# GAT and graph-convolution block: second-layer bias folded into the feature evacuation on VectorE, new guards on the shared PSUM bank pH, and new stage lags and order on all five engines

A Trainium2 kernel in raw Bass, reviewed for correctness before it was run.

## The reference

~~~python
import numpy as np
import jax
import jax.numpy as jnp
def _softmax(x, axis=-1):
    return jax.nn.softmax(x, axis=axis)
def _gelu(x):
    return jax.nn.gelu(x, approximate=True)
def _silu(x):
    return jax.nn.silu(x)
def _sigmoid(x):
    return jax.nn.sigmoid(x)
def _layernorm(x, axis=-1, eps=1e-05):
    m = jnp.mean(x, axis=axis, keepdims=True)
    v = jnp.var(x, axis=axis, keepdims=True)
    return (x - m) / jnp.sqrt(v + eps)
def _scatter_add(tgt, idx, src, axis=0):
    return tgt.at[idx].add(src)
def _segment_sum(src, seg, n):
    return jax.ops.segment_sum(src, seg, n)
kernel_name = 'mk_adj_preln_d2_adj_r2_21fa0e'
def setup_inputs(seed: int=0):
    np.random.seed(seed)
    _w = jnp.asarray
    def _rec_inputs():
        import jax
        import jax.numpy as jnp
        _gk = jax.random.key(seed)
        x = -1.394e-06 + 0.9999 * jax.random.normal(jax.random.fold_in(_gk, 1), (64, 128, 256), jnp.float32)
        _a = jax.random.bernoulli(jax.random.fold_in(_gk, 2), 0.015625, (64, 128, 128))
        adj = _a.astype(jnp.int32)
        return (x, adj)
    x, adj = _rec_inputs()
    def _L0_gnn_setup():
        import jax, jax.numpy as jnp
        import numpy as np
        NEG_INF = -1000000000.0
        NEG_SLOPE = 0.2
        def gat_layer(x, mask, W, a_src, a_dst, bias, concat):
            B, N, _ = x.shape
            H, F = a_src.shape
            xl = (x @ W).reshape(B, N, H, F)
            asrc = jnp.einsum('bnhf,hf->bnh', xl, a_src)
            adst = jnp.einsum('bnhf,hf->bnh', xl, a_dst)
            e = jax.nn.leaky_relu(asrc[:, :, None, :] + adst[:, None, :, :], NEG_SLOPE)
            e = jnp.where(mask[..., None], e, NEG_INF)
            attn = jax.nn.softmax(e, axis=1)
            out = jnp.einsum('bsdh,bshf->bdhf', attn, xl)
            if concat:
                out = out.reshape(B, N, H * F)
            else:
                out = out.mean(axis=2)
            return out + bias
        key = jax.random.key(seed)
        ks = jax.random.split(key, 10)
        B, N, Din, Fh, H, Dout = (8, 512, 256, 128, 4, 256)
        s = 0.05
        return {'adj': jax.random.randint(ks[0], (B, N, N), 0, 2, dtype=jnp.int32), 'x': jax.random.normal(ks[1], (B, N, Din), dtype=jnp.float32), 'W1': jax.random.normal(ks[2], (Din, H * Fh), dtype=jnp.float32) * s, 'att_src1': jax.random.normal(ks[3], (H, Fh), dtype=jnp.float32) * s, 'att_dst1': jax.random.normal(ks[4], (H, Fh), dtype=jnp.float32) * s, 'b1': jax.random.normal(ks[5], (H * Fh,), dtype=jnp.float32) * s, 'W2': jax.random.normal(ks[6], (H * Fh, Dout), dtype=jnp.float32) * s, 'att_src2': jax.random.normal(ks[7], (1, Dout), dtype=jnp.float32) * s, 'att_dst2': jax.random.normal(ks[8], (1, Dout), dtype=jnp.float32) * s, 'b2': jax.random.normal(ks[9], (Dout,), dtype=jnp.float32) * s}
    _L0_gnn_all = _L0_gnn_setup()
    _L0_gnn_in = {k: v for k, v in _L0_gnn_all.items() if k in ('W1', 'att_src1', 'att_dst1', 'b1', 'W2', 'att_src2', 'att_dst2', 'b2')}
    del _L0_gnn_all
    def _L1_gnn_setup():
        import jax, jax.numpy as jnp
        import numpy as np
        B, N, D = (32, 128, 256)
        DIR = 2
        NUM_LABELS = 16
        key = jax.random.key(seed)
        k1, k2, k3, k4 = jax.random.split(key, 4)
        feature = jax.random.normal(k1, (B, N, D), dtype=jnp.float32)
        graph = jax.random.randint(k2, (B, N, N), 0, NUM_LABELS, dtype=jnp.int64)
        weights = jax.random.normal(k3, (DIR, D, D), dtype=jnp.float32) * (1.0 / np.sqrt(D))
        stdv = 1.0 / np.sqrt(D)
        bias = jax.random.uniform(k4, (NUM_LABELS, D), dtype=jnp.float32, minval=-stdv, maxval=stdv)
        return {'feature': feature, 'graph': graph, 'weights': weights, 'bias': bias}
    _L1_gnn_all = _L1_gnn_setup()
    _L1_gnn_in = {k: v for k, v in _L1_gnn_all.items() if k in ('weights', 'bias')}
    del _L1_gnn_all
    return {'x': x, 'adj': adj, 'L0_gnn_W1': _L0_gnn_in['W1'], 'L0_gnn_att_src1': _L0_gnn_in['att_src1'], 'L0_gnn_att_dst1': _L0_gnn_in['att_dst1'], 'L0_gnn_b1': _L0_gnn_in['b1'], 'L0_gnn_W2': _L0_gnn_in['W2'], 'L0_gnn_att_src2': _L0_gnn_in['att_src2'], 'L0_gnn_att_dst2': _L0_gnn_in['att_dst2'], 'L0_gnn_b2': _L0_gnn_in['b2'], 'L1_gnn_weights': _L1_gnn_in['weights'], 'L1_gnn_bias': _L1_gnn_in['bias']}
def reference(x, adj, L0_gnn_W1, L0_gnn_att_src1, L0_gnn_att_dst1, L0_gnn_b1, L0_gnn_W2, L0_gnn_att_src2, L0_gnn_att_dst2, L0_gnn_b2, L1_gnn_weights, L1_gnn_bias):
    import jax
    import jax.numpy as jnp
    def _L0_gnn_ref(adj, x, W1, att_src1, att_dst1, b1, W2, att_src2, att_dst2, b2):
        import jax, jax.numpy as jnp
        import numpy as np
        NEG_INF = -1000000000.0
        NEG_SLOPE = 0.2
        def gat_layer(x, mask, W, a_src, a_dst, bias, concat):
            B, N, _ = x.shape
            H, F = a_src.shape
            xl = (x @ W).reshape(B, N, H, F)
            asrc = jnp.einsum('bnhf,hf->bnh', xl, a_src)
            adst = jnp.einsum('bnhf,hf->bnh', xl, a_dst)
            e = jax.nn.leaky_relu(asrc[:, :, None, :] + adst[:, None, :, :], NEG_SLOPE)
            e = jnp.where(mask[..., None], e, NEG_INF)
            attn = jax.nn.softmax(e, axis=1)
            out = jnp.einsum('bsdh,bshf->bdhf', attn, xl)
            if concat:
                out = out.reshape(B, N, H * F)
            else:
                out = out.mean(axis=2)
            return out + bias
        B, N, _ = adj.shape
        mask = (adj > 0) | jnp.eye(N, dtype=bool)[None]
        h = jax.nn.elu(gat_layer(x, mask, W1, att_src1, att_dst1, b1, concat=True))
        h = gat_layer(h, mask, W2, att_src2, att_dst2, b2, concat=False)
        return h
    def _L1_gnn_ref(feature, graph, weights, bias):
        import jax, jax.numpy as jnp
        import numpy as np
        B, N, D = (32, 128, 256)
        DIR = 2
        NUM_LABELS = 16
        out = feature + jnp.einsum('bni,doi->bno', feature, weights)
        out = out + jnp.take(bias, graph, axis=0).sum(axis=2)
        return out
    h = jnp.maximum(_layernorm(x, axis=-1), 0.0)
    x = x + _L0_gnn_ref(adj, h, L0_gnn_W1, L0_gnn_att_src1, L0_gnn_att_dst1, L0_gnn_b1, L0_gnn_W2, L0_gnn_att_src2, L0_gnn_att_dst2, L0_gnn_b2)
    h = jnp.maximum(_layernorm(x, axis=-1), 0.0)
    x = x + _L1_gnn_ref(h, adj, L1_gnn_weights, L1_gnn_bias)
    return x
_drawn_inputs = setup_inputs
def setup_inputs(seed=0):
    import zlib
    import numpy as np
    out = dict(_drawn_inputs(seed))
    spreads = {}
    factors = {'L0_gnn_att_src1': 7.131,
     'L0_gnn_att_dst1': 28.811,
     'L0_gnn_b1': 3.056,
     'L0_gnn_att_src2': 7.971,
     'L0_gnn_att_dst2': 36.413,
     'L0_gnn_b2': 2.821}
    for name, (base, spread) in spreads.items():
        noise = np.random.default_rng([zlib.crc32(name.encode()), seed]).standard_normal(out[name].shape)
        drawn = base * np.exp(spread * noise) if base else spread * noise
        out[name] = jnp.asarray(drawn.astype(out[name].dtype))
    for name, factor in factors.items():
        out[name] = (out[name] * factor).astype(out[name].dtype)
    return out
~~~

## The kernel before

This version passed the check below.

Parts that the change does not touch are left out, as marked.

~~~python
import concourse.bass as bass
from concourse import mybir
from contextlib import ExitStack
def gat_graphconv_block(
    nc: bass.Bass,
    x: bass.AP,
    adj: bass.AP,
    W1: bass.AP,
    att_src1: bass.AP,
    att_dst1: bass.AP,
    b1: bass.AP,
    W2: bass.AP,
    att_src2: bass.AP,
    att_dst2: bass.AP,
    b2: bass.AP,
    W3: bass.AP,
    label_bias: bass.AP,
    out: bass.AP,
):
    F32 = mybir.dt.float32
    F32R = mybir.dt.float32r
    BF16 = mybir.dt.bfloat16
    I32 = mybir.dt.int32
    ALU = mybir.AluOpType
    ACT = mybir.ActivationFunctionType
    AX = mybir.AxisListType
    G, N, D = x.shape
    LABELS = label_bias.shape[0]
    H, FH = att_src1.shape
    HF = H * FH
    KD = D // 128
    KH = HF // 128
    C2 = D + 2
    SLOPE = 0.2
    EPS = 1e-5
    NEG = -float(2 ** 32)
    LO = 32
    ROWS = LO + 8
    ROWS1 = 32
    ONES = 64
    CW = 72
    TURN = 4
    AHEAD = 8
# ... lines 44 to 68 left out
    with ExitStack() as ctx:
        def sb(name, shape, dt=F32):
            return ctx.enter_context(nc.sbuf_tensor(name, shape, dt))
        def pb(name, shape):
            return ctx.enter_context(nc.psum_tensor(name, shape, F32))
        def sem(name):
            return ctx.enter_context(nc.semaphore(name))
# ... lines 76 to 185 left out
        s_src2 = [sem(f"src2_dma{j}") for j in range(2)]
        s_w1dma, s_w2dma, s_w3dma, s_labdma, s_labrow = (sem(n) for n in ("w1dma", "w2dma", "w3dma", "labdma", "labrow"))
        s_ident, s_consts, s_prep, s_w3T, s_w3ready, s_w1ready, s_w2ready = (
            sem(n) for n in ("ident", "consts", "prep", "w3T", "w3ready", "w1ready", "w2ready"))
        s_one = sem("one_row")
        s_rowsdma, s_spread, s_b1 = sem("rowsdma"), sem("rows_spread"), sem("b1_known")
        s_w1hi, s_w1lo, s_w2hi, s_w2lo = (sem(n) for n in ("w1hi", "w1lo", "w2hi", "w2lo"))
        s_w2sum, s_less = sem("w2_summed"), sem("excess_known")
        s_bn1, s_mv1, s_rs1a, s_rs1, s_hn = (sem(n) for n in ("bn1_done", "mv1_done", "rs1a", "rs1", "hn_done"))
        s_n0, s_mask, s_xb = sem("n0_done"), sem("mask_done"), sem("x_biased")
        s_T0, s_hThi, s_hTlo = sem("T0"), sem("hThi"), sem("hTlo")
        s_xl1, s_lo1, s_xlsb = sem("xl1"), sem("rows1_low"), sem("xl_sb")
        s_R1, s_rows1, s_z1, s_sc1, s_L1, s_max1, s_exp1, s_rsum1, s_P1 = (
            sem(n) for n in ("R1", "rows1_sb", "z1", "scaled1", "leaky1", "max1", "exp1", "rsum1_done", "P1_done"))
        s_PT, s_PT1, s_attn1, s_E, s_elu_a, s_h1, s_h1hi, s_h1lo = (
            sem(n) for n in ("PT", "PT1_sb", "attn1", "elu_exp", "elu_a", "h1_done", "h1hi", "h1lo"))
        s_xl2, s_ab2hi, s_n0col, s_ab2, s_xl2sb = sem("xl2"), sem("ab2hi"), sem("n0col"), sem("ab2_done"), sem("xl2_sb")
        s_R2, s_rows2, s_z2, s_sc2, s_L2, s_max2, s_exp2, s_rsum2, s_P2 = (
            sem(n) for n in ("R2", "rows2_sb", "z2", "scaled2", "leaky2", "max2", "exp2", "rsum2_done", "P2_done"))
# ... lines 205 to 211 left out
        FIX = LABELS
        STORES = 16 * (G // 2)
        def of_graph(tile, g, width, graphs=1):
            return tile[:, bass.ds(g * width, graphs * width)]
        def landed(g, p):
# ... lines 217 to 220 left out
        def _(sp):
            def load(g, p):
                if p % 2:
                    return
                if after(g, 4):
                    sp.wait_ge(s_n0, g - 2)
                    sp.wait_ge(s_bn1, g - 2)
                sp.dma_start(of_graph(x_all, g, D, 2).rearrange("n (g c) -> n g c", g=2),
                             x_v[:, bass.ds(g, 2), :]).then_inc(s_x[p // 2], 16)
                sp.dma_start(of_graph(adj_all, g, N, 2).rearrange("n (g c) -> n g c", g=2),
                             adj_v[:, bass.ds(g, 2), :]).then_inc(s_adj[p // 2], 16)
            def spread_src1(g, p):
                sp.wait_ge(s_lo1, g + 1)
                sp.dma_start(rhs1[p][ONES:ONES + 3, :, :].bitcast(F32),
                             lhs1[p][LO - 2 * H:LO + H, :].bitcast(F32)).then_inc(s_src1[p % 2], 16)
            def spread_src2(g, p):
                sp.wait_ge(s_rows2, g + 1)
                sp.dma_start(rhs2[p][ONES:ONES + 2, :].bitcast(F32), lhs2[p][2:4, :].bitcast(F32)).then_inc(s_src2[p % 2], 16)
            def store(g, p):
                if p % 2 == 0:
                    return
                sp.wait_ge(s_out, g + 1)
                sp.dma_start(out_v[:, bass.ds(g - 1, 2), :],
                             of_graph(x_all, g - 1, D, 2).rearrange("n (g c) -> n g c", g=2)).then_inc(s_stored, 16)
            pipeline(sp, [(store, 8), (load, -6), (spread_src1, -1), (spread_src2, 2)])
            sp.wait_ge(s_label, 1)
            largest = sp.value_load(top_int[0:1, 0:1], min_val=0, max_val=LABELS - 1)
            sp.wait_ge(s_stored, STORES)
            with sp.If(largest > 1):
                sp.dma_start(bias_bc[:, :, :], label_bias.unsqueeze(0).broadcast_to([128, LABELS, D])).then_inc(s_biasdma, 16)
                with sp.Fori(0, G) as g:
                    sp.wait_ge(s_fixed, FIX * (g + 1))
                    sp.dma_start(out_v[:, bass.ds(g, 1), :],
                                 of_graph(x_all, g, D).rearrange("n (g c) -> n g c", g=1)).then_inc(s_restored, 16)
                sp.wait_ge(s_restored, 16 * G)
        @block.gpsimd
        def _(pool):
# ... lines 258 to 264 left out
            pool.affine_select(out=off_diag[:, :], in_=off_diag[:, :], compare_op=ALU.not_equal, fill=0.0,
                               base=0, pattern=[[-1, 128]], channel_multiplier=1).then_inc(s_ident, 1)
            def inverse_std1(g, p):
                if p % 2:
                    return
                pool.wait_ge(s_mv1, g + 2)
                if after(g, 4):
                    pool.wait_ge(s_hn, g - 2)
                pool.tensor_tensor(ve1[:, p:p + 2], mv1[:, p:p + 2, 1], eps_col[:, :], ALU.add).then_inc(s_rs1a, 2)
                pool.wait_ge(s_rs1a, g + 2)
                pool.tensor_tensor(rstd1[:, p:p + 2], ve1[:, p:p + 2], minus_half[:, :], ALU.pow).then_inc(s_rs1, 2)
            def split_h1(g, p):
                pool.wait_ge(s_h1hi, g + 1)
                if after(g, 2):
                    pool.wait_ge(s_xl2, g - 1)
                pool.tensor_tensor(h1_lo[p][:, :, :].rearrange("p a b -> p (a b)"), h1[p][:, :],
                                   h1_hi[p][:, :, :].rearrange("p a b -> p (a b)").bitcast(F32),
                                   ALU.subtract).then_inc(s_h1lo, 1)
            def inverse_std2(g, p):
                pool.wait_ge(s_mv2, g + 1)
                if after(g, 2):
                    pool.wait_ge(s_h2n, g - 1)
                pool.tensor_tensor(ve2[p][:, :], mv2[p][:, 1:2], eps_col[:, 0:1], ALU.add).then_inc(s_rs2a, 1)
                pool.wait_ge(s_rs2a, g + 1)
                pool.tensor_tensor(rstd2[p][:, :], ve2[p][:, :], minus_half[:, 0:1], ALU.pow).then_inc(s_rs2, 1)
            def normalise1(g, p):
                pool.wait_ge(s_rsum1, g + 1)
                if after(g, 2):
                    pool.wait_ge(s_PT, g - 1)
                pool.tensor_tensor(P1[p][:, :, :], L1[p][:, :, :],
                                   rsum1[p][:, :].unsqueeze(2).broadcast_to([128, H, 128]), ALU.mult).then_inc(s_P1, 1)
            def low_h(g, p):
                pool.wait_ge(s_hThi, g + 1)
                if after(g, 2):
                    pool.wait_ge(s_xl1, g - 1)
                pool.tensor_tensor(hT_lo[p][:, :, :], hT_f[p][:, :, :], hT_hi[p][:, :, :].bitcast(F32),
                                   ALU.subtract).then_inc(s_hTlo, 1)
            def low_h2(g, p):
                pool.wait_ge(s_h2hi, g + 1)
                if after(g, 2):
                    pool.wait_ge(s_fin, g - 1)
                pool.tensor_tensor(h2T_lo[p][:, :, :], h2T_f[p][:, :, :], h2T_hi[p][:, :, :].bitcast(F32),
                                   ALU.subtract).then_inc(s_h2lo, 1)
            def mask_off_diagonal(g, p):
                if p % 2:
                    return
                pool.wait_ge(s_ident, 6)
                pool.wait_ge(s_n0, g + 2)
                pair = of_graph(mask_all, g, N, 2).rearrange("p (g d) -> p g d", g=2)
                pool.tensor_tensor(pair, pair, off_diag[:, :].unsqueeze(1).broadcast_to([128, 2, 128]),
                                   ALU.mult).then_inc(s_mask, 2)
            def add_bias2(g, p):
                if first(g):
                    pool.wait_ge(s_less, 1)
                pool.wait_ge(s_hn, g + 1)
                pool.tensor_tensor(of_graph(x_all, g, D), of_graph(x_all, g, D), b2_bc[:, :], ALU.add).then_inc(s_xb, 1)
            def low_w1(g, p):
                if not first(g):
                    return
                pool.wait_ge(s_w1hi, 1)
                pool.tensor_tensor(w1_lo[:, :, :], w1_f[:, :, :], w1_hi[:, :, :].bitcast(F32), ALU.subtract).then_inc(s_w1lo, 1)
            def low_w2(g, p):
                if not first(g):
                    return
                pool.wait_ge(s_w2hi, 1)
                pool.tensor_tensor(w2_lo[:, :, 0:D], w2_f[:, :, :], w2_hi[:, :, 0:D].bitcast(F32),
                                   ALU.subtract).then_inc(s_w2lo, 1)
            pipeline(pool, [(add_bias2, 2), (low_h, -2), (inverse_std2, 4), (inverse_std1, -3), (mask_off_diagonal, -2), (low_h2, 5),
                            (normalise1, 0), (split_h1, 1), (low_w1, -3), (low_w2, 0)])
        @block.scalar
        def _(act):
            act.dma_start(w1_f[:, :, :], W1.rearrange("(k p) n -> p k n", p=128)).then_inc(s_w1dma, 16)
            for j, a in enumerate((att_src1, att_dst1)):
                act.dma_start(rows_in[:, j, :], a.rearrange("h f -> (h f)").unsqueeze(0)).then_inc(s_rowsdma, 16)
            act.dma_start(rows_in[:, 2, :], b1.unsqueeze(0)).then_inc(s_rowsdma, 16)
            act.dma_start(w2_f[:, :, :], W2.rearrange("(k p) n -> p k n", p=128)).then_inc(s_w2dma, 16)
            for j, a in enumerate((att_src2, att_dst2)):
                act.dma_start(att2_bc[:, j, :], a.broadcast_to([128, D])).then_inc(s_w2dma, 16)
            act.dma_start(b2_bc[:, :], b2.unsqueeze(0).broadcast_to([128, D])).then_inc(s_w2dma, 16)
            for j in range(2):
                act.dma_start(w3_f[:, j, :, :], W3[j].rearrange("(k o) i -> o k i", o=128)).then_inc(s_w3dma, 16)
            act.dma_start(lab[:, :, :], label_bias[0:2, :].unsqueeze(0)).then_inc(s_labdma, 16)
            def place_label_rows(g, p):
                if not first(g):
                    return
                act.wait_ge(s_consts, 1)
                act.wait_ge(s_w3ready, 2)
                for j in range(2):
                    act.dma_start(label_rows[LO * j:LO * j + 2, :].bitcast(F32),
                                  lab_parts[:, 2 * j:2 * j + 2, :].bitcast(F32)).then_inc(s_labrow, 16)
            def no_edges(g, p):
                if p % 2 == 0:
                    act.wait_ge(s_adj[p // 2], landed(g, p))
                act.activation(of_graph(mask_all, g, N), of_graph(adj_all, g, N), ACT.Relu, bias=1.0, scale=-1.0,
                               accum_out=of_graph(n0_all, g, 1)).then_inc(s_n0, 1)
            def relu_h(g, p):
                act.wait_ge(s_T0, g + 1)
                if after(g, 2):
# ... lines 363 to 365 left out
                act.activation(hT_f[p][:, :, :], psum, ACT.Relu)
                act.activation(hT_hi[p][:, :, :], psum, ACT.Relu).then_inc(s_hThi, 1)
            def score_rows1(g, p):
                act.wait_ge(s_R1, g + 1)
                if after(g, 2):
                    act.wait_ge(s_z1, g - 1)
                act.activation(lhs1[p][0:ROWS1, :], pH[0:ROWS1, 0:128], ACT.Copy).then_inc(s_rows1, 1)
            def scaled1(g, p):
                act.wait_ge(s_z1, g + 1)
                if after(g, 2):
                    act.wait_ge(s_P1, g - 1)
                act.activation(L1[p][:, :, :].rearrange("p h s -> p (h s)"), pZ[:, :], ACT.Copy, scale=SLOPE).then_inc(s_sc1, 1)
            def exp1(g, p):
                act.wait_ge(s_max1, g + 1)
                for h in range(H):
                    last = act.activation(L1[p][:, h, :], L1[p][:, h, :], ACT.Exp, bias=nmax1[p][:, h:h + 1],
                                          accum_out=sum1[p][:, h:h + 1])
                last.then_inc(s_exp1, 1)
            def copy_PT1(g, p):
                act.wait_ge(s_PT, g + 1)
                if after(g, 2):
                    act.wait_ge(s_attn1, g - 1)
                act.activation(PT1[p][:, :, :].rearrange("p h s -> p (h s)"), pA[:, :], ACT.Copy).then_inc(s_PT1, 1)
            def elu_exp(g, p):
                if first(g):
                    act.wait_ge(s_consts, 1)
# ... lines 392 to 394 left out
                act.activation(elu_e[p][:, :], pA[:, :], ACT.Exp, bias=minus_one).then_inc(s_E, 1)
            def score_rows2(g, p):
                act.wait_ge(s_R2, g + 1)
                if after(g, 4):
                    act.wait_ge(s_fin, g - 3)
                act.activation(lhs2[p][0:ROWS, :], pC[p][0:ROWS, 0:128], ACT.Copy).then_inc(s_rows2, 1)
            def scaled2(g, p):
                act.wait_ge(s_z2, g + 1)
                if after(g, 2):
                    act.wait_ge(s_P2, g - 1)
                act.activation(L2[p][:, :], pC[p][:, 0:128], ACT.Copy, scale=SLOPE).then_inc(s_sc2, 1)
            def exp2(g, p):
                act.wait_ge(s_max2, g + 1)
                act.activation(L2[p][:, :], L2[p][:, :], ACT.Exp, bias=nmax2[p][:, :],
                               accum_out=sum2[p][:, :]).then_inc(s_exp2, 1)
            def copy_PT2(g, p):
                act.wait_ge(s_P2T, g + 1)
                if after(g, 2):
                    act.wait_ge(s_attn2, g - 1)
                act.activation(PT2[p][:, :], pC[p][:, 0:128], ACT.Copy).then_inc(s_PT2, 1)
            def relu_h2(g, p):
                act.wait_ge(s_T2, g + 1)
                if after(g, 2):
                    act.wait_ge(s_h2lo, g - 1)
                    act.wait_ge(s_fin, g - 1)
                psum = pH[:, 0:D].rearrange("p (k n) -> p k n", k=KD)
                act.activation(h2T_f[p][:, :, :], psum, ACT.Relu)
                act.activation(h2T_hi[p][:, :, :], psum, ACT.Relu).then_inc(s_h2hi, 1)
            def high_h1(g, p):
                act.wait_ge(s_h1, g + 1)
                if after(g, 2):
                    act.wait_ge(s_xl2, g - 1)
                act.activation(h1_hi[p][:, :, :].rearrange("p a b -> p (a b)"), h1[p][:, :], ACT.Copy).then_inc(s_h1hi, 1)
            def features2(g, p):
                act.wait_ge(s_ab2, g + 1)
                if after(g, 2):
                    act.wait_ge(s_attn2, g - 1)
                act.activation(xl2[p][:, :], pY[:, 0:D], ACT.Copy).then_inc(s_xl2sb, 1)
            def copy_b1(g, p):
                if not first(g):
                    return
                act.wait_ge(s_spread, 3)
                act.activation(b1_bc[:, :], pY[:, :], ACT.Identity, bias=1.0).then_inc(s_b1, 1)
            def high_w1(g, p):
                if not first(g):
                    return
                act.wait_ge(s_w1dma, 16)
                act.activation(w1_hi[:, :, :], w1_f[:, :, :], ACT.Copy).then_inc(s_w1hi, 1)
            def high_w2(g, p):
                if not first(g):
                    return
                act.wait_ge(s_w2dma, 64)
                act.activation(w2_hi[:, :, 0:D], w2_f[:, :, :], ACT.Copy).then_inc(s_w2hi, 1)
            pipeline(act, [(scaled2, 4), (exp1, 1), (exp2, 4), (high_w1, -3), (high_w2, 0), (elu_exp, 2), (score_rows2, 3), (copy_b1, -1),
                           (score_rows1, -1), (scaled1, 0), (high_h1, 2), (no_edges, -5), (copy_PT2, 4), (relu_h2, 5),
                           (features2, 3), (copy_PT1, 1), (relu_h, -2), (place_label_rows, 3)])
        @block.vector
        def _(dve):
            prep = [0]
            def link(ins):
                prep[0] += 1
                ins.then_inc(s_prep, 1)
                dve.wait_ge(s_prep, prep[0])
            for p in range(2):
                dve.memset(ab2[p][:, :].bitcast(F32), 0.0)
# ... lines 460 to 480 left out
            dve.tensor_copy(ident_bf[:, 0:1], ident[:, 0:1]).then_inc(s_consts, 1)
            def weigh_w1_src(g, p):
                if not first(g):
                    return
# ... lines 485 to 488 left out
                dve.tensor_reduce(w1_scores[:, 0, :], w1_att[:, 0, :].rearrange("p (m f) -> p m f", f=FH), AX.X, ALU.add)
            def weigh_w1_dst(g, p):
                if not first(g):
                    return
# ... lines 493 to 503 left out
                dve.tensor_tensor(w1_att_cols[:, :, 0, 2 * H:3 * H], cols[:, :, 1, :], high[:, :, 1, :].bitcast(F32),
                                  ALU.subtract).then_inc(s_w1ready, 1)
            def weigh_w2_src(g, p):
                if not first(g):
                    return
# ... lines 509 to 511 left out
                dve.tensor_reduce(w2_scores[:, 0, :], w2_att[:, 0, :].rearrange("p (k n) -> p k n", k=KH), AX.X, ALU.add)
            def weigh_w2_dst(g, p):
                if not first(g):
                    return
# ... lines 516 to 520 left out
                dve.tensor_tensor(w2_lo[:, :, D:C2], scores, w2_hi[:, :, D:C2].bitcast(F32), ALU.subtract).then_inc(s_w2ready, 1)
            def take_off_excess(g, p):
                if not first(g):
                    return
# ... lines 525 to 581 left out
            def largest_labels(g, p):
                if p % 2 == 0:
                    return
                dve.wait_ge(s_n0, g + 1)
                dve.tensor_reduce(of_graph(top_label, (g - 1) // 2, 1), of_graph(adj_all, g - 1, N, 2),
                                  AX.X, ALU.max).then_inc(s_top, 1)
            def largest_of_rows(g, p):
                if not isinstance(g, int) or g != G - 1:
                    return
                dve.wait_ge(s_top, G // 2)
                dve.tensor_reduce(top[:, :], top_label[:, :], AX.X, ALU.max).then_inc(s_top, 1)
            def largest_label(g, p):
                if not isinstance(g, int) or g != G - 1:
                    return
                dve.wait_ge(s_toprow, 1)
                link(dve.tensor_reduce(top_row[:, :], pX[0:1, 0:128], AX.X, ALU.max))
                dve.tensor_copy(top_int[:, :], top_row[:, :]).then_inc(s_label, 1)
            def layer_norm1(g, p):
                dve.wait_ge(s_rs1, g + 1)
                if after(g, 2):
                    dve.wait_ge(s_T0, g - 1)
                dve.scalar_tensor_tensor(hn[p][:, :], of_graph(x_all, g, D), mv1[:, p, 0:1],
                                         rstd1[:, p:p + 1].broadcast_to([128, D]), ALU.subtract, ALU.mult).then_inc(s_hn, 1)
            def layer_norm2(g, p):
                dve.wait_ge(s_rs2, g + 1)
                if after(g, 2):
                    dve.wait_ge(s_T2, g - 1)
                dve.scalar_tensor_tensor(h2n[p][:, :], of_graph(x_all, g, D), mv2[p][:, 0:1],
                                         rstd2[p][:, :].broadcast_to([128, D]), ALU.subtract, ALU.mult).then_inc(s_h2n, 1)
            def low_rows1(g, p):
                dve.wait_ge(s_rows1, g + 1)
                dve.tensor_tensor(lhs1[p][LO:LO + ROWS1, :], pH[0:ROWS1, 0:128], lhs1[p][0:ROWS1, :].bitcast(F32),
                                  ALU.subtract).then_inc(s_lo1, 1)
            def features1(g, p):
                dve.wait_ge(s_xl1, g + 1)
                if after(g, 2):
                    dve.wait_ge(s_attn1, g - 1)
                if first(g):
                    dve.wait_ge(s_b1, 1)
                dve.tensor_tensor(xl[p][:, :], pX[:, :], b1_bc[:, :], ALU.add).then_inc(s_xlsb, 1)
            def leaky1(g, p):
                dve.wait_ge(s_sc1, g + 1)
                dve.tensor_tensor(L1[p][:, :, :].rearrange("p h s -> p (h s)"), pZ[:, :],
                                  L1[p][:, :, :].rearrange("p h s -> p (h s)"), ALU.max).then_inc(s_L1, 1)
            def max1(g, p):
                dve.wait_ge(s_L1, g + 1)
                dve.tensor_reduce(nmax1[p][:, :], L1[p][:, :, :], AX.X, ALU.max, negate=True).then_inc(s_max1, 1)
            def recip1(g, p):
                dve.wait_ge(s_exp1, g + 1)
                dve.reciprocal(rsum1[p][:, :], sum1[p][:, :]).then_inc(s_rsum1, 1)
            def elu_max(g, p):
                dve.wait_ge(s_E, g + 1)
                if after(g, 2):
                    dve.wait_ge(s_h1lo, g - 1)
                dve.scalar_tensor_tensor(h1[p][:, :], elu_e[p][:, :], 1.0, pA[:, :], ALU.min, ALU.max).then_inc(s_h1, 1)
            def high_scores2(g, p):
                dve.wait_ge(s_xl2, g + 1)
                if after(g, 2):
                    dve.wait_ge(s_R2, g - 1)
                dve.tensor_copy(ab2[p][:, 2:LO + 3:LO], pY[:, D:C2]).then_inc(s_ab2hi, 1)
            def zero_counts(g, p):
                dve.wait_ge(s_n0, g + 1)
                if after(g, 2):
                    dve.wait_ge(s_R2, g - 1)
                dve.tensor_copy(ab2[p][:, 1:LO + 2:LO], of_graph(n0_all, g, 1).broadcast_to([128, 2])).then_inc(s_n0col, 1)
            def low_scores2(g, p):
                dve.wait_ge(s_ab2hi, g + 1)
                dve.tensor_tensor(ab2[p][:, 3:LO + 4:LO], pY[:, D:C2], ab2[p][:, 2:LO + 3:LO].bitcast(F32),
                                  ALU.subtract).then_inc(s_ab2, 1)
            def leaky2(g, p):
                dve.wait_ge(s_sc2, g + 1)
                dve.tensor_tensor(L2[p][:, :], pC[p][:, 0:128], L2[p][:, :], ALU.max).then_inc(s_L2, 1)
            def max2(g, p):
                dve.wait_ge(s_L2, g + 1)
                dve.tensor_reduce(nmax2[p][:, :], L2[p][:, :], AX.X, ALU.max, negate=True).then_inc(s_max2, 1)
            def recip2(g, p):
                dve.wait_ge(s_exp2, g + 1)
                dve.reciprocal(rsum2[p][:, :], sum2[p][:, :]).then_inc(s_rsum2, 1)
            def normalise2(g, p):
                dve.wait_ge(s_rsum2, g + 1)
                if after(g, 2):
                    dve.wait_ge(s_P2T, g - 1)
                dve.tensor_tensor(P2[p][:, :], L2[p][:, :], rsum2[p][:, :].broadcast_to([128, 128]), ALU.mult).then_inc(s_P2, 1)
            def residual1(g, p):
                dve.wait_ge(s_attn2, g + 1)
                dve.wait_ge(s_xb, g + 1)
                dve.tensor_tensor(of_graph(x_all, g, D), pC[p][:, 0:D], of_graph(x_all, g, D), ALU.add).then_inc(s_x2, 1)
            def stats2(g, p):
                dve.wait_ge(s_ident, 6)
                dve.wait_ge(s_x2, g + 1)
                dve.bn_stats(bn2[p][:, :], of_graph(x_all, g, D)).then_inc(s_bn2, 1)
            def aggregate2(g, p):
                dve.wait_ge(s_ident, 6)
                dve.wait_ge(s_bn2, g + 1)
                dve.bn_aggr(mv2[p][:, :], bn2[p][:, :]).then_inc(s_mv2, 1)
            def residual2(g, p):
                dve.wait_ge(s_fin, g + 1)
                dve.wait_ge(s_h2n, g + 1)
                dve.tensor_tensor(of_graph(x_all, g, D), pF[:, 0:D], of_graph(x_all, g, D), ALU.add).then_inc(s_out, 1)
            pipeline(dve, [(weigh_w2_dst, 0), (max2, 4), (high_scores2, 3), (zero_counts, 3), (take_off_excess, 2), (low_scores2, 3),
                           (weigh_w1_src, -2), (features1, 1), (layer_norm2, 5), (sum_w3, 1), (recip2, 4), (recip1, 1),
                           (elu_max, 2), (normalise2, 4), (low_rows1, -1), (layer_norm1, -2), (release1, -4), (leaky1, 0),
                           (aggregate1, -4), (residual2, 7), (max1, 0), (residual1, 4), (weigh_w1_dst, -2),
                           (largest_labels, 3), (split_w3, 3), (weigh_w2_src, -2), (stats2, 4), (release2, 4),
                           (label_terms, 2), (stats1, -5), (aggregate2, 4), (leaky2, 3), (largest_of_rows, 3),
                           (largest_label, 6)])
            dve.wait_ge(s_label, 1)
            labelled = dve.value_load(top_int[0:1, 0:1], min_val=0, max_val=LABELS - 1)
            with dve.If(labelled > 1):
                for j in range(LABELS - 2):
                    link(dve.memset(label_no[:, j:j + 1], float(j + 2)))
                dve.wait_ge(s_biasdma, 16)
                dve.tensor_tensor(bias_bc[:, 2:, :], bias_bc[:, 2:, :],
                                  bias_bc[:, 1:2, :].broadcast_to([128, LABELS - 2, D]), ALU.subtract).then_inc(s_diff, 1)
                dve.wait_ge(s_diff, 1)
                with dve.Fori(0, G) as g:
# ... lines 698 to 700 left out
                    dve.wait_ge(s_fixed, FIX * g + 1)
                    dve.tensor_reduce(label_count[:, :], is_label[:, :, :], AX.X, ALU.add).then_inc(s_fixed, 1)
                    for j in range(LABELS - 2):
                        dve.wait_ge(s_fixed, FIX * g + 2 + j)
                        dve.scalar_tensor_tensor(of_graph(x_all, g, D), bias_bc[:, j + 2, :], label_count[:, j:j + 1],
                                                 of_graph(x_all, g, D), ALU.mult, ALU.add).then_inc(s_fixed, 1)
        @block.tensor
        def _(pe):
# ... lines 709 to 713 left out
            def transpose_w3(g, p):
# ... lines 715 to 721 left out
                mm.then_inc(s_w3T, 1)
            def sum_w2(g, p):
                if not first(g):
                    return
                pe.wait_ge(s_w2ready, 1)
                pe.wait_ge(s_b1, 1)
                for k in range(KH):
                    pe.matmul(pY[:, 0:D], minus_ones[:, :], w2_f[:, k, :], start=(k == 0), stop=(k == KH - 1))
                for k in range(2 * KH):
                    mm = pe.matmul(pY[:, D:D + 1], minus_ones[:, :], w2_scores[:, k // KH, k % KH:k % KH + 1],
                                   start=(k == 0), stop=(k == 2 * KH - 1))
                mm.then_inc(s_w2sum, 1)
            def transpose_h(g, p):
                pe.wait_ge(s_hn, g + 1)
                if after(g, 7):
                    pe.wait_ge(s_h2hi, g - 6)
                elif g:
                    pe.wait_ge(s_lo1, g)
                for k in range(KD):
                    mm = pe.transpose(pH[:, k * 128:(k + 1) * 128], hn[p][:, k * 128:(k + 1) * 128], ident[:, :])
                mm.then_inc(s_T0, 1)
            def score_terms1(g, p):
                if first(g):
                    pe.wait_ge(s_w1ready, 1)
                pe.wait_ge(s_hTlo, g + 1)
                for k in range(KD):
                    pe.matmul(pH[0:CW, 0:128], w1_att_cols[:, k, 0, :], hT_hi[p][:, k, :], start=(k == 0), stop=False)
                    mm = pe.matmul(pH[0:CW, 0:128], w1_att_cols[:, k, 1, :], hT_lo[p][:, k, :], start=False, stop=(k == KD - 1))
                mm.then_inc(s_R1, 1)
            def project1(g, p):
                if first(g):
                    pe.wait_ge(s_w1lo, 1)
                pe.wait_ge(s_hTlo, g + 1)
                if after(g, 1):
                    pe.wait_ge(s_xlsb, g)
# ... lines 757 to 760 left out
                mm.then_inc(s_xl1, 1)
            def scores1(g, p):
                pe.wait_ge(s_mask, g + 1)
                if after(g, 1):
                    pe.wait_ge(s_L1, g)
# ... lines 766 to 770 left out
            def transpose_P1(g, p):
# ... lines 772 to 776 left out
                mm.then_inc(s_PT, 1)
            def attend1(g, p):
                pe.wait_ge(s_PT1, g + 1)
                pe.wait_ge(s_xlsb, g + 1)
# ... lines 781 to 783 left out
                mm.then_inc(s_attn1, 1)
            def project2(g, p):
                if first(g):
                    pe.wait_ge(s_less, 1)
                    pe.wait_ge(s_w2lo, 1)
                pe.wait_ge(s_h1lo, g + 1)
                if after(g, 1):
                    pe.wait_ge(s_xl2sb, g)
                for k in range(KH):
                    pe.matmul(pY[:, 0:C2], h1_hi[p][:, k, :], w2_hi[:, k, :], start=(k == 0), stop=False)
                    pe.matmul(pY[:, 0:C2], h1_hi[p][:, k, :], w2_lo[:, k, :], start=False, stop=False)
                    mm = pe.matmul(pY[:, 0:C2], h1_lo[p][:, k, :], w2_hi[:, k, :], start=False, stop=(k == KH - 1))
                mm.then_inc(s_xl2, 1)
            def transpose_scores2(g, p):
                pe.wait_ge(s_ab2, g + 1)
                pe.wait_ge(s_n0col, g + 1)
                if after(g, 2):
                    pe.wait_ge(s_x2, g - 1)
                pe.matmul(pC[p][0:CW, 0:128], ab2[p][:, :], ident_r[:, :], start=True, stop=True).then_inc(s_R2, 1)
            def scores2(g, p):
                pe.wait_ge(s_src2[p % 2], copied(g, p))
                z2 = pC[p][:, 0:128]
                pe.matmul(z2, of_graph(mask_all, g, N), ident_bf[:, :], start=True, stop=False)
                pe.matmul(z2, lhs2[p][:, :], rhs2[p][:, :], start=False, stop=True).then_inc(s_z2, 1)
            def transpose_P2(g, p):
                pe.wait_ge(s_P2, g + 1)
                pe.transpose(pC[p][:, 0:128], P2[p][:, :], ident[:, :]).then_inc(s_P2T, 1)
            def attend2(g, p):
                pe.wait_ge(s_PT2, g + 1)
                pe.wait_ge(s_xl2sb, g + 1)
                pe.matmul(pC[p][:, 0:D], PT2[p][:, :], xl2[p][:, :], start=True, stop=True).then_inc(s_attn2, 1)
            def transpose_h2(g, p):
                pe.wait_ge(s_h2n, g + 1)
                pe.wait_ge(s_lo1, upto(g, 7))
                if isinstance(g, int) and g + 6 >= G:
                    pe.wait_ge(s_h2hi, g)
                for k in range(KD):
                    mm = pe.transpose(pH[:, k * 128:(k + 1) * 128], h2n[p][:, k * 128:(k + 1) * 128], ident[:, :])
                mm.then_inc(s_T2, 1)
            def convolve(g, p):
                if first(g):
                    pe.wait_ge(s_w3ready, 3)
                    pe.wait_ge(s_labrow, 32)
                pe.wait_ge(s_h2lo, g + 1)
# ... lines 828 to 831 left out
                    pe.matmul(pF[:, 0:D], h2T_hi[p][:, k, :], w3_lo[:, k, :], start=False, stop=False)
                    pe.matmul(pF[:, 0:D], h2T_lo[p][:, k, :], w3_hi[:, k, :], start=False, stop=False)
                pe.matmul(pF[:, 0:D], lhs2[p][:, :], label_rows[:, :], start=False, stop=True).then_inc(s_fin, 1)
            def gather_top_label(g, p):
                if not isinstance(g, int) or g != G - 1:
                    return
                pe.wait_ge(s_top, G // 2 + 1)
                pe.wait_ge(s_xlsb, G)
                pe.matmul(pX[0:1, 0:128], top[:, :], ident[:, :], start=True, stop=True).then_inc(s_toprow, 1)
            pipeline(pe, [(transpose_scores2, 3), (score_terms1, -1), (scores1, 0), (project1, 0), (transpose_P2, 4), (transpose_h2, 5),
                          (transpose_P1, 1), (attend2, 4), (transpose_w3, 2), (transpose_h, -2), (scores2, 3), (project2, 2),
                          (sum_w2, 0), (attend1, 1), (convolve, 6), (gather_top_label, 5)])
_INS = ["x", "adj", "L0_gnn_W1", "L0_gnn_att_src1", "L0_gnn_att_dst1", "L0_gnn_b1", "L0_gnn_W2", "L0_gnn_att_src2",
        "L0_gnn_att_dst2", "L0_gnn_b2", "L1_gnn_weights", "L1_gnn_bias"]
def kernel(**inputs):
    import numpy as np
    import concourse.bacc as bacc
    from concourse.bass_utils import run_bass_kernel_spmd
    nc = bacc.Bacc("TRN2", target_bir_lowering=False, num_devices=1)
    arrays, args = {}, []
    for name in _INS:
        a = np.ascontiguousarray(inputs[name])
        arrays[f"in_{name}"] = a
        args.append(nc.dram_tensor(f"in_{name}", a.shape, mybir.dt.from_np(a.dtype), kind="ExternalInput").ap())
    args.append(nc.dram_tensor("out", inputs["x"].shape, mybir.dt.float32, kind="ExternalOutput").ap())
# ... lines 857 to 860 left out
~~~

## The change

The change removes the GpSimd pass that added `b2_bc` to `x_all`. It adds that bias while the second layer's features leave PSUM, relying on each softmax row summing to one, and so moves `features2` from ScalarE to VectorE. The software pipeline is then rescheduled with new lags and a new in-step order on every engine. The waits around `pH` are rewritten so that each step runs `transpose_h`, `transpose_h2` and `score_terms1` in that order.

~~~diff
--- before.py
+++ after.py
@@ -191,9 +191,9 @@
         s_rowsdma, s_spread, s_b1 = sem("rowsdma"), sem("rows_spread"), sem("b1_known")
         s_w1hi, s_w1lo, s_w2hi, s_w2lo = (sem(n) for n in ("w1hi", "w1lo", "w2hi", "w2lo"))
         s_w2sum, s_less = sem("w2_summed"), sem("excess_known")
         s_bn1, s_mv1, s_rs1a, s_rs1, s_hn = (sem(n) for n in ("bn1_done", "mv1_done", "rs1a", "rs1", "hn_done"))
-        s_n0, s_mask, s_xb = sem("n0_done"), sem("mask_done"), sem("x_biased")
+        s_n0, s_mask = sem("n0_done"), sem("mask_done")
         s_T0, s_hThi, s_hTlo = sem("T0"), sem("hThi"), sem("hTlo")
         s_xl1, s_lo1, s_xlsb = sem("xl1"), sem("rows1_low"), sem("xl_sb")
         s_R1, s_rows1, s_z1, s_sc1, s_L1, s_max1, s_exp1, s_rsum1, s_P1 = (
             sem(n) for n in ("R1", "rows1_sb", "z1", "scaled1", "leaky1", "max1", "exp1", "rsum1_done", "P1_done"))
@@ -241,9 +241,9 @@
                     return
                 sp.wait_ge(s_out, g + 1)
                 sp.dma_start(out_v[:, bass.ds(g - 1, 2), :],
                              of_graph(x_all, g - 1, D, 2).rearrange("n (g c) -> n g c", g=2)).then_inc(s_stored, 16)
-            pipeline(sp, [(store, 8), (load, -6), (spread_src1, -1), (spread_src2, 2)])
+            pipeline(sp, [(spread_src2, 3), (store, 7), (load, -6), (spread_src1, -2)])
             sp.wait_ge(s_label, 1)
             largest = sp.value_load(top_int[0:1, 0:1], min_val=0, max_val=LABELS - 1)
             sp.wait_ge(s_stored, STORES)
             with sp.If(largest > 1):
@@ -312,13 +312,8 @@
                 pool.wait_ge(s_n0, g + 2)
                 pair = of_graph(mask_all, g, N, 2).rearrange("p (g d) -> p g d", g=2)
                 pool.tensor_tensor(pair, pair, off_diag[:, :].unsqueeze(1).broadcast_to([128, 2, 128]),
                                    ALU.mult).then_inc(s_mask, 2)
-            def add_bias2(g, p):
-                if first(g):
-                    pool.wait_ge(s_less, 1)
-                pool.wait_ge(s_hn, g + 1)
-                pool.tensor_tensor(of_graph(x_all, g, D), of_graph(x_all, g, D), b2_bc[:, :], ALU.add).then_inc(s_xb, 1)
             def low_w1(g, p):
                 if not first(g):
                     return
                 pool.wait_ge(s_w1hi, 1)
@@ -328,10 +323,10 @@
                     return
                 pool.wait_ge(s_w2hi, 1)
                 pool.tensor_tensor(w2_lo[:, :, 0:D], w2_f[:, :, :], w2_hi[:, :, 0:D].bitcast(F32),
                                    ALU.subtract).then_inc(s_w2lo, 1)
-            pipeline(pool, [(add_bias2, 2), (low_h, -2), (inverse_std2, 4), (inverse_std1, -3), (mask_off_diagonal, -2), (low_h2, 5),
-                            (normalise1, 0), (split_h1, 1), (low_w1, -3), (low_w2, 0)])
+            pipeline(pool, [(split_h1, 2), (low_w2, 0), (inverse_std2, 5), (low_h2, 6), (low_h, -2), (normalise1, 0), (inverse_std1, -4),
+                            (low_w1, -4), (mask_off_diagonal, -3)])
         @block.scalar
         def _(act):
             act.dma_start(w1_f[:, :, :], W1.rearrange("(k p) n -> p k n", p=128)).then_inc(s_w1dma, 16)
             for j, a in enumerate((att_src1, att_dst1)):
@@ -424,13 +419,8 @@
                 act.wait_ge(s_h1, g + 1)
                 if after(g, 2):
                     act.wait_ge(s_xl2, g - 1)
                 act.activation(h1_hi[p][:, :, :].rearrange("p a b -> p (a b)"), h1[p][:, :], ACT.Copy).then_inc(s_h1hi, 1)
-            def features2(g, p):
-                act.wait_ge(s_ab2, g + 1)
-                if after(g, 2):
-                    act.wait_ge(s_attn2, g - 1)
-                act.activation(xl2[p][:, :], pY[:, 0:D], ACT.Copy).then_inc(s_xl2sb, 1)
             def copy_b1(g, p):
                 if not first(g):
                     return
                 act.wait_ge(s_spread, 3)
@@ -444,11 +434,11 @@
                 if not first(g):
                     return
                 act.wait_ge(s_w2dma, 64)
                 act.activation(w2_hi[:, :, 0:D], w2_f[:, :, :], ACT.Copy).then_inc(s_w2hi, 1)
-            pipeline(act, [(scaled2, 4), (exp1, 1), (exp2, 4), (high_w1, -3), (high_w2, 0), (elu_exp, 2), (score_rows2, 3), (copy_b1, -1),
-                           (score_rows1, -1), (scaled1, 0), (high_h1, 2), (no_edges, -5), (copy_PT2, 4), (relu_h2, 5),
-                           (features2, 3), (copy_PT1, 1), (relu_h, -2), (place_label_rows, 3)])
+            pipeline(act, [(scaled1, 0), (no_edges, -3), (scaled2, 4), (score_rows1, -1), (high_h1, 2), (score_rows2, 3), (copy_PT1, 1),
+                           (high_w1, -3), (exp2, 4), (exp1, 0), (relu_h, -2), (elu_exp, 1), (copy_PT2, 4), (high_w2, -1),
+                           (copy_b1, -3), (relu_h2, 5), (place_label_rows, 4)])
         @block.vector
         def _(dve):
             prep = [0]
             def link(ins):
@@ -650,8 +640,15 @@
                                   ALU.subtract).then_inc(s_ab2, 1)
             def leaky2(g, p):
                 dve.wait_ge(s_sc2, g + 1)
                 dve.tensor_tensor(L2[p][:, :], pC[p][:, 0:128], L2[p][:, :], ALU.max).then_inc(s_L2, 1)
+            def features2(g, p):
+                if first(g):
+                    dve.wait_ge(s_less, 1)
+                dve.wait_ge(s_xl2, g + 1)
+                if after(g, 2):
+                    dve.wait_ge(s_attn2, g - 1)
+                dve.tensor_tensor(xl2[p][:, :], pY[:, 0:D], b2_bc[:, :], ALU.add).then_inc(s_xl2sb, 1)
             def max2(g, p):
                 dve.wait_ge(s_L2, g + 1)
                 dve.tensor_reduce(nmax2[p][:, :], L2[p][:, :], AX.X, ALU.max, negate=True).then_inc(s_max2, 1)
             def recip2(g, p):
@@ -663,9 +660,9 @@
                     dve.wait_ge(s_P2T, g - 1)
                 dve.tensor_tensor(P2[p][:, :], L2[p][:, :], rsum2[p][:, :].broadcast_to([128, 128]), ALU.mult).then_inc(s_P2, 1)
             def residual1(g, p):
                 dve.wait_ge(s_attn2, g + 1)
-                dve.wait_ge(s_xb, g + 1)
+                dve.wait_ge(s_hn, g + 1)
                 dve.tensor_tensor(of_graph(x_all, g, D), pC[p][:, 0:D], of_graph(x_all, g, D), ALU.add).then_inc(s_x2, 1)
             def stats2(g, p):
                 dve.wait_ge(s_ident, 6)
                 dve.wait_ge(s_x2, g + 1)
@@ -677,15 +674,14 @@
             def residual2(g, p):
                 dve.wait_ge(s_fin, g + 1)
                 dve.wait_ge(s_h2n, g + 1)
                 dve.tensor_tensor(of_graph(x_all, g, D), pF[:, 0:D], of_graph(x_all, g, D), ALU.add).then_inc(s_out, 1)
-            pipeline(dve, [(weigh_w2_dst, 0), (max2, 4), (high_scores2, 3), (zero_counts, 3), (take_off_excess, 2), (low_scores2, 3),
-                           (weigh_w1_src, -2), (features1, 1), (layer_norm2, 5), (sum_w3, 1), (recip2, 4), (recip1, 1),
-                           (elu_max, 2), (normalise2, 4), (low_rows1, -1), (layer_norm1, -2), (release1, -4), (leaky1, 0),
-                           (aggregate1, -4), (residual2, 7), (max1, 0), (residual1, 4), (weigh_w1_dst, -2),
-                           (largest_labels, 3), (split_w3, 3), (weigh_w2_src, -2), (stats2, 4), (release2, 4),
-                           (label_terms, 2), (stats1, -5), (aggregate2, 4), (leaky2, 3), (largest_of_rows, 3),
-                           (largest_label, 6)])
+            pipeline(dve, [(recip2, 4), (residual2, 7), (normalise2, 4), (take_off_excess, 2), (stats1, -5), (weigh_w1_src, -3),
+                           (zero_counts, 2), (largest_labels, 7), (label_terms, 0), (layer_norm2, 5), (layer_norm1, -3),
+                           (features1, 0), (weigh_w1_dst, -3), (split_w3, 3), (release1, -5), (recip1, 0), (aggregate1, -5),
+                           (high_scores2, 2), (elu_max, 1), (low_scores2, 2), (residual1, 4), (weigh_w2_dst, -1), (leaky1, -1),
+                           (leaky2, 3), (low_rows1, -2), (max2, 3), (release2, 4), (max1, -1), (stats2, 4), (weigh_w2_src, -2),
+                           (sum_w3, 0), (features2, 2), (aggregate2, 4), (largest_of_rows, 7), (largest_label, 7)])
             dve.wait_ge(s_label, 1)
             labelled = dve.value_load(top_int[0:1, 0:1], min_val=0, max_val=LABELS - 1)
             with dve.If(labelled > 1):
                 for j in range(LABELS - 2):
@@ -732,19 +728,19 @@
                                    start=(k == 0), stop=(k == 2 * KH - 1))
                 mm.then_inc(s_w2sum, 1)
             def transpose_h(g, p):
                 pe.wait_ge(s_hn, g + 1)
-                if after(g, 7):
-                    pe.wait_ge(s_h2hi, g - 6)
-                elif g:
+                if after(g, 1):
                     pe.wait_ge(s_lo1, g)
                 for k in range(KD):
                     mm = pe.transpose(pH[:, k * 128:(k + 1) * 128], hn[p][:, k * 128:(k + 1) * 128], ident[:, :])
                 mm.then_inc(s_T0, 1)
             def score_terms1(g, p):
                 if first(g):
                     pe.wait_ge(s_w1ready, 1)
                 pe.wait_ge(s_hTlo, g + 1)
+                if after(g, 7):
+                    pe.wait_ge(s_h2hi, g - 6)
                 for k in range(KD):
                     pe.matmul(pH[0:CW, 0:128], w1_att_cols[:, k, 0, :], hT_hi[p][:, k, :], start=(k == 0), stop=False)
                     mm = pe.matmul(pH[0:CW, 0:128], w1_att_cols[:, k, 1, :], hT_lo[p][:, k, :], start=False, stop=(k == KD - 1))
                 mm.then_inc(s_R1, 1)
@@ -813,10 +809,11 @@
                 pe.wait_ge(s_xl2sb, g + 1)
                 pe.matmul(pC[p][:, 0:D], PT2[p][:, :], xl2[p][:, :], start=True, stop=True).then_inc(s_attn2, 1)
             def transpose_h2(g, p):
                 pe.wait_ge(s_h2n, g + 1)
-                pe.wait_ge(s_lo1, upto(g, 7))
-                if isinstance(g, int) and g + 6 >= G:
+                pe.wait_ge(s_hThi, upto(g, 8))
+                if isinstance(g, int) and g + 7 >= G:
+                    pe.wait_ge(s_lo1, G)
                     pe.wait_ge(s_h2hi, g)
                 for k in range(KD):
                     mm = pe.transpose(pH[:, k * 128:(k + 1) * 128], h2n[p][:, k * 128:(k + 1) * 128], ident[:, :])
                 mm.then_inc(s_T2, 1)
@@ -837,11 +834,11 @@
                     return
                 pe.wait_ge(s_top, G // 2 + 1)
                 pe.wait_ge(s_xlsb, G)
                 pe.matmul(pX[0:1, 0:128], top[:, :], ident[:, :], start=True, stop=True).then_inc(s_toprow, 1)
-            pipeline(pe, [(transpose_scores2, 3), (score_terms1, -1), (scores1, 0), (project1, 0), (transpose_P2, 4), (transpose_h2, 5),
-                          (transpose_P1, 1), (attend2, 4), (transpose_w3, 2), (transpose_h, -2), (scores2, 3), (project2, 2),
-                          (sum_w2, 0), (attend1, 1), (convolve, 6), (gather_top_label, 5)])
+            pipeline(pe, [(transpose_scores2, 3), (transpose_P1, 1), (project1, 0), (transpose_h, -2), (attend1, 1), (project2, 2),
+                          (transpose_P2, 4), (transpose_h2, 5), (sum_w2, 0), (scores1, -1), (scores2, 3), (transpose_w3, 1),
+                          (attend2, 4), (score_terms1, -2), (convolve, 6), (gather_top_label, 7)])
 _INS = ["x", "adj", "L0_gnn_W1", "L0_gnn_att_src1", "L0_gnn_att_dst1", "L0_gnn_b1", "L0_gnn_W2", "L0_gnn_att_src2",
         "L0_gnn_att_dst2", "L0_gnn_b2", "L1_gnn_weights", "L1_gnn_bias"]
 def kernel(**inputs):
     import numpy as np
~~~

## The check

The check is the build for the chip, then a run in the instruction-level simulator with its race detector on. The run must end, and the outputs must be finite and agree with the reference within bounds. The ways it can end:

A. it passes
B. a data race: two accesses to the same memory (SBUF, PSUM or DRAM) that nothing orders, a PSUM bank conflict among them
C. a semaphore race: a wait that different increments can meet, or an increment or clear that is not ordered with a wait and can change what the wait sees
D. deadlock or hang: instructions wait on each other for ever, whether the build finds the cycle, the simulator stops, or the run times out
E. NaN or inf turns up in an output or on the way
F. wrong values: finite, but they differ from the reference by more than the check allows
G. a read of memory that was never written or still holds another tile's data, or an access out of bounds
H. the build refuses the kernel: no space, an operand or instruction that the hardware rules do not allow, or a check of the builder such as low-precision accumulation
I. the chip stops the program with an error

## The review, before the run

Notation: a stage with lag n handles graph g at step g+n.

**pH (highest visible risk).** At step t PE runs `transpose_h(t+2)`, `transpose_h2(t-5)`, `score_terms1(t+2)`.
- `transpose_h(g)` follows `score_terms1(g-1)`. `pe.wait_ge(s_lo1, g)` covers `low_rows1(g-1)`, which itself waited for `score_rows1(g-1)`.
- `transpose_h2(g)` follows `transpose_h(g+7)`. `pe.wait_ge(s_hThi, upto(g, 8))` is met once `relu_h(g+7)` has read.
- `score_terms1(g)` follows `transpose_h2(g-7)`. `pe.wait_ge(s_h2hi, g - 6)` is exactly `relu_h2(g-7)`. For g < 7 no such transpose exists, and `s_hTlo` covers `relu_h(g)`.
- Tail: from g = G-7 there is no `transpose_h`. `s_lo1 >= G` plus `s_h2hi >= g` cover the last `score_terms1` and the previous `transpose_h2`.

**pY and xl2.**
- `features2(g)` waits `s_xl2`, then `s_attn2 >= g-1` for the two-deep `xl2`.
- It runs after `high_scores2` and `low_scores2` of the same graph on the same in-order engine. `project2`'s `s_xl2sb >= g` therefore still covers every read of pY, although the `s_ab2` wait is gone.
- The add has one PSUM input. The PSUM page of the Trainium skill allows at most one for VectorE.

**b2_bc.** `take_off_excess(0)` precedes `features2(0)` in step 2, and `s_less` is waited on as well.

**x_all.** With `add_bias2` gone, `residual1` needs only `layer_norm1` finished, and `s_hn >= g+1` gives that. Nothing still waits on `s_xb`.

**Deadlock.** The forward-looking waits of the steady steps are these:
- `leaky1`, `leaky2` and `low_rows1` at VectorE step t wait for ScalarE step t+1, positions 1, 3 and 4.
- `mask_off_diagonal` at step t waits for `no_edges` at step t+1.

ScalarE can finish step t first. Its last steady wait, `relu_h2(t-5)`, needs `layer_norm2(t-5)`, which is VectorE position 10, ahead of `leaky1` at 23. `layer_norm2` needs `inverse_std2`, which precedes `mask_off_diagonal` on GpSimd. `score_rows1(t+1)` at step t needs `score_terms1(t+1)` at PE step t-1. No cycle was found.

Prologue: `inverse_std1(0)` at step -4 needs `aggregate1(1)` at step -4. `sum_w2` at step 0 needs `weigh_w2_dst` at -1 and `copy_b1` at -3. Both are reachable. At the end, `largest_of_rows`, `gather_top_label` and `largest_label` all fall at step G+6 in a legal order.

**Reuse, found safe.**
- `sum1`, `nmax1` and `rsum1` are ordered by exp1/max1 program order and `s_P1`.
- `mv1` has four slots: `layer_norm1(g)` at g-3 precedes `stats1(g+4)` at g-1, and `aggregate1(g+4)` waits for the `s_bn1` increment of that `stats1`.
- The load semaphores are guarded by `s_n0` and `s_bn1` at g-2.
- `s_src1` and `s_src2` are never double-booked: the second DMA is issued only after the earlier scores matmul has waited.

**Numerics.** `b2_bc` also removes the column sum of W2 caused by `h1` being elu+1. Adding it makes `xl2` smaller, and the rows of P2 sum to one.

**Least trust: `s_w3ready`.** It is a shared counter. `place_label_rows` waits for 2 and `convolve` for 3, so it appears to count `sum_w3`, `label_terms` and `split_w3`. The old order was sum (lag 1), label (2), split (3). Now `(label_terms, 0)` at position 9 precedes `(sum_w3, 0)` at position 31.

If the hidden `transpose_w3` waits for 1, the label increment meets it. By step 1 PE has otherwise seen VectorE only up to `low_rows1(2)`, position 25 of step 0, so the summed W3 would be read without an order. A wait of 2 would make it sound. Values would probably survive in time, because the PE first waits on a later row DMA. `place_label_rows` and `convolve` are sound in either order.

A second unseen point is `release2`, which now runs before `stats2`. It is harmless if it only guards `mv2`.

Chances: A 0.56, B 0.28, C 0.03, D 0.05, E 0.01, F 0.03, G 0.01, H 0.02, I 0.01.

Forecast: A

## The result

The version failed with a data race.

~~~text
RaceCondition: Single-core race (core 0)
READ(x_all) without proper synchronization with prior op WRITE(x_all) that updates w3dma to 16, but this READ only waited on w3dma >= 0. The prior op is SDMA packets on HWDGE queue of Activation (qActDynamicHW) engines 0,1,2,3,4,5,6,7,8,9,10,11,12,13,14,15 (#8 on engine 0).
Prior Instruction I-828 : ACT DMACopy out=[dt.float32@x_all_set+13312:[[16384, 128], [256, 2], [1, 256]]] in=[dt.float32@in_L1_gnn_weights_set:[[256, 128], [32768, 2], [1, 256]]] queue=qActDynamicHW mode=Copy oob_is_err=True cce_op=AluOpType.bypass single_packet=False ant_dge_precooked=True  update:S[w3dma]+=16
Current Instruction I-3667 :  PE Matmult wait:S[w3ready]>=1 out=[dt.float32@pF_set:[[512, 128], [1, 128]]] in=[dt.float32@ident_set:[[128, 128], [1, 128]], dt.float32@x_all_set+13312:[[16384, 128], [1, 128]]] start_tensor_calc=True stop_tensor_calc=True is_transpose=True tile_size=(128, 128) tile_position=(0, 0) 
~~~

## The repair

A later version passed the same check. Against the failing version:

~~~diff
--- before.py
+++ after.py
@@ -670,19 +670,19 @@
             def aggregate2(g, p):
                 dve.wait_ge(s_ident, 6)
                 dve.wait_ge(s_bn2, g + 1)
                 dve.bn_aggr(mv2[p][:, :], bn2[p][:, :]).then_inc(s_mv2, 1)
             def residual2(g, p):
                 dve.wait_ge(s_fin, g + 1)
                 dve.wait_ge(s_h2n, g + 1)
                 dve.tensor_tensor(of_graph(x_all, g, D), pF[:, 0:D], of_graph(x_all, g, D), ALU.add).then_inc(s_out, 1)
             pipeline(dve, [(recip2, 4), (residual2, 7), (normalise2, 4), (take_off_excess, 2), (stats1, -5), (weigh_w1_src, -3),
-                           (zero_counts, 2), (largest_labels, 7), (label_terms, 0), (layer_norm2, 5), (layer_norm1, -3),
+                           (zero_counts, 2), (largest_labels, 7), (label_terms, 1), (layer_norm2, 5), (layer_norm1, -3),
                            (features1, 0), (weigh_w1_dst, -3), (split_w3, 3), (release1, -5), (recip1, 0), (aggregate1, -5),
                            (high_scores2, 2), (elu_max, 1), (low_scores2, 2), (residual1, 4), (weigh_w2_dst, -1), (leaky1, -1),
                            (leaky2, 3), (low_rows1, -2), (max2, 3), (release2, 4), (max1, -1), (stats2, 4), (weigh_w2_src, -2),
                            (sum_w3, 0), (features2, 2), (aggregate2, 4), (largest_of_rows, 7), (largest_label, 7)])
             dve.wait_ge(s_label, 1)
             labelled = dve.value_load(top_int[0:1, 0:1], min_val=0, max_val=LABELS - 1)
             with dve.If(labelled > 1):
                 for j in range(LABELS - 2):
                     link(dve.memset(label_no[:, j:j + 1], float(j + 2)))
~~~

## Why

**The fault.** `s_w3ready` is one counter, and its consumers tell three producers apart by ordinal. The rescheduled VectorE list swaps two of those producers with `(label_terms, 0)` and `(sum_w3, 0)`.

The visible waits fix the ordinals. `place_label_rows`, which copies `lab_parts`, has `act.wait_ge(s_w3ready, 2)`. `convolve`, which needs the split weights, has `pe.wait_ge(s_w3ready, 3)`. The tool message supplies the remaining one: the PE transpose carries `wait:S[w3ready]>=1`. In the passing version the lags were `sum_w3` 1, `label_terms` 2 and `split_w3` 3, so a value of 1 meant "W3 is loaded and summed".

After the change, a stage with lag n handles graph 0 at step n. Both first-graph stages therefore fall in step 0. `label_terms` is the 9th entry of the VectorE list and `sum_w3` is the 31st. The label stage now makes the first increment, and a value of 1 says nothing about W3.

**The order of events.**
- ScalarE issues the W3 loads with `act.dma_start(w3_f[:, j, :, :], W3[j].rearrange("(k o) i -> o k i", o=128)).then_inc(s_w3dma, 16)`. The message shows that `w3_f` lies inside `x_all`: column 13312 is 52 × 256, which is graph 52's slot.
- VectorE passes `label_terms` in step 0 and raises `w3ready` to 1.
- PE reaches `(transpose_w3, 1)` in step 1. Its latest knowledge of VectorE from visible waits is `pe.wait_ge(s_lo1, g)` in `transpose_h(3)`. That is `low_rows1(2)`, the 25th entry of step 0, ahead of `sum_w3`.
- The transpose's own wait is already met. PE has no path to the W3 load, so the tool says the read "only waited on w3dma >= 0".

Both increments come from VectorE in program order, so this is not a semaphore race. The unordered pair is the DMA write and the PE read.

**The repair.** It changes one number: `(label_terms, 0)` becomes `(label_terms, 1)`. `sum_w3` then runs in step 0, `label_terms` in step 1 and `split_w3` in step 3. The first increment belongs to the sum again, so the wait for 1 carries the order from the load through the sum to PE. This cures the fault, because the read now really follows the data. It does not merely silence the check.

The repair keeps the new lags of `transpose_w3` and `sum_w3`, so those are not the fault in themselves. The bias folding, the `features2` move and the `pH` guards are untouched and passed with it.

A sturdier form would give each producer its own semaphore, so that what a wait stands for no longer depends on list order (not run).

**Not settled.** The bodies of `sum_w3`, `label_terms` and `transpose_w3` are left out. That the first two increment `s_w3ready`, and that `sum_w3` waits on `s_w3dma`, follows from the message and the one-number repair. Whether the sum is written in place at column 13312, so that PE also raced with VectorE, is not shown. Whether the values in this run would have been wrong is not shown either.

## On a chip

The chip could do harm: PE could transpose W3 before the load has landed or before the two directions are summed, giving wrong weights that depend on timing. The Trainium skill's "DMA: Bandwidth & Descriptors" says only the full completion count shows that the data has landed, and that nothing orders DMAs across the 16 engines, so a later DMA's arrival does not show that W3 has landed. No chip run is shown, and the early loads may often arrive in time.

## The review in hindsight

The review found the cause and chose another letter. Under least trust it named the counter, both list positions and `low_rows1(2)` as the limit of what PE knew. The message confirms the counter, and the rest agrees with the printed lists. It then left the matter conditional: "If the hidden `transpose_w3` waits for 1, the label increment meets it", set against "A wait of 2 would make it sound".

The body was left out, but the visible waits made 1 the likelier value. `place_label_rows` needs the label rows and waits for 2. `convolve` needs the split and waits for 3. Each waits for its producer's ordinal in the old order sum, label, split. A transpose of W3 needs only the sum, which was first. A wait of 2 would have held it for label rows that it does not use.

"Values would probably survive in time, because the PE first waits on a later row DMA" bears on wrong values (F), not on B. The check runs a race detector, and another DMA's arrival does not order the W3 load. With that weighed, B deserved more than 0.28.

The sections on `pH`, pY, `x_all` and deadlock agree with the repaired version, which keeps all that code and passes.

## What to carry to other kernels

Where several producers on one in-order engine raise one semaphore and consumers wait for 1, 2 and 3, the meaning of each value is the producers' program order. After any rescheduling, list the increments in their new order and check every wait value against the producer it stands for. Where one wait is out of sight, the values in the other consumers can show the convention. Likely arrival in time does not replace a wait, because a race detector asks for an order and a later DMA's completion need not give one.
